# A change to a kernel

A Trainium2 kernel in raw Bass. Each change is traced through the code before it is run; then its result is given, and at the end why.

## The inputs

From the reference program:

~~~python
kernel_name = 'mk_gps_d1_gnn_r8_5b1157'
~~~

The reference program's inputs, by name, type and shape:

~~~text
x: float32 [1250, 768]
src: int32 [40000]
dst: int32 [40000]
edge_type_3: int32 [40000]
L0_gnn_W1: float32 [3, 768, 768]
L0_gnn_q1: float32 [768, 4]
L0_gnn_k1: float32 [768, 4]
L0_gnn_b1: float32 [768]
L0_gnn_W2: float32 [3, 768, 768]
L0_gnn_q2: float32 [768, 1]
L0_gnn_k2: float32 [768, 1]
L0_gnn_b2: float32 [768]
L0_mix_W_qkv: float32 [768, 2304]
L0_mix_b_qkv: float32 [2304]
L0_mix_W_out: float32 [768, 768]
L0_mix_b_out: float32 [768]
L0_ffn_weight_t: int8 [768, 768]
L0_ffn_bias: float32 [768]
~~~

## The kernel

This version passes the check below. Parts that the changes do not touch are left out, as marked.

~~~python
from contextlib import ExitStack
import concourse.bass as bass
from concourse import mybir
F32 = mybir.dt.float32
F16 = mybir.dt.float16
BF16 = mybir.dt.bfloat16
I32 = mybir.dt.int32
I8 = mybir.dt.int8
U16 = mybir.dt.uint16
ALU = mybir.AluOpType
ACT = mybir.ActivationFunctionType
AX = mybir.AxisListType
ds = bass.ds
P = 128
N = 1250
D = 768
E = 40000
R = 3
H = 4
HD = D // H
K6 = D // P
NB = -(-N // P)
NPAD = NB * P
TAIL = N - (NB - 1) * P
WD = 42
WK = WD * R
NW = -(-N // WD)
ND = NW * WD
DB = 3 * WD
NDB = ND // DB
DTAIL = N - (NDB - 1) * DB
ET = 125
NT = E // ET
NP = NT // 2
CW = 384
XH = 2 * HD + 2
# ... lines 37 to 39 left out
EARLY = 5
PARTS = ((0, 6), (6, NDB))
NRG = 4
RG = NPAD // NRG
BIG = -1e30
GW = 2 * DB
NG = ND // GW
M2_0 = 1
KEEP = 12800
WT_TILES = 2 * R * K6
PW = 25
OHS = 4
MAGIC = 12582912.0
def build(nc, x, src, dst, et, W1, q1, k1, b1, W2, q2, k2, b2, Wqkv, bqkv, Wo, bo, wf, bf, W1t, W2t, out):
    ctx = ExitStack()
    with ctx:
        def sem(name):
            return ctx.enter_context(nc.semaphore(name))
        base = 16512
        used = [base]
        def keep(name, shape, dt, size):
            n = size
            for s in shape[1:]:
                n *= s
            t = nc.alloc_sbuf_tensor_at(name, shape, dt, offset=used[0])
            used[0] += -(-n // 32) * 32
            return t
        def place(name, shape, dt, offset):
            return nc.alloc_sbuf_tensor_at(name, shape, dt, offset=base + KEEP + -(-offset // 32) * 32)
        ident = keep("ident", [P, P], F32, 4)
# ... lines 70 to 95 left out
        xt_hi = place("xt_hi", [P, K6, NPAD], F16, 0)
        xt_lo = place("xt_lo", [P, K6, NPAD], F16, 15360)
# ... lines 98 to 100 left out
        X = place("X", [P, NB, D], F32, 67584)
        KF = place("KF", [P, NB, D], F32, 98304)
        V = place("V", [P, NB, K6, P + 1], F32, 129024)
        QF = place("QF", [P, K6, NPAD], F32, 159984)
# ... lines 105 to 126 left out
        hn = [place(f"hn{j}", [P, NDB, CW], F32, 72288 + 15360 * j) for j in range(2)]
        kq2 = place("kq2", [2 * R, NPAD], F32, 82944)
        CT = place("CT", [P, NB, R, ND], U16, 124160)
# ... lines 130 to 196 left out
        ps = ctx.enter_context(nc.psum_tensor("ps", [P, 8, 512], F32))
        ps16 = ps[:, :, :].bitcast(F16)
        def scratch(name, shape, dt):
            return nc.dram_tensor(name, shape, dt, kind="Internal").ap()
# ... lines 201 to 209 left out
        h_d = scratch("h_d", (ND, D), F32)
        y_d = scratch("y_d", (ND, D), F32)
        def sub(t, i):
            v = t[:, ds(i, 1)]
            if len(v.shape) == 2:
                return v
            names = "abcd"[:len(v.shape) - 2]
            return v.rearrange(f"p o {' '.join(names)} -> p (o {names[0]}) {' '.join(names[1:])}")
# ... lines 218 to 225 left out
        tr_done = sem("tr_done")
        th_done = sem("th_done")
        tl_done = sem("tl_done")
# ... lines 229 to 286 left out
        tq_st = sem("tq_st")
        xrh_in = [sem(f"xrh_in{j}") for j in range(2)]
        qb_in = [sem(f"qb_in{j}") for j in range(2)]
        b1_in = sem("b1_in")
        one_done = sem("one_done")
        leak_done = sem("leak_done")
        v_step = sem("v_step")
        x_done = sem("x_done")
        p_done = sem("p_done")
        phi_done = sem("phi_done")
        plo_done = sem("plo_done")
        mm_done = sem("mm_done")
        he_done = sem("he_done")
        hz_step = sem("hz_step")
        hm_step = sem("hm_step")
        hx_step = sem("hx_step")
        hf_done = sem("hf_done")
        h_st = sem("h_st")
        hn_in = [sem(f"hn_in{j}") for j in range(2)]
        pad_done = sem("pad_done")
        kq2_st = sem("kq2_st")
        k2_in = sem("k2_in")
        mb_in = [sem(f"mb_in{j}") for j in range(2)]
        mk2_step = sem("mk2_step")
        q2_in = sem("q2_in")
        x2_in = [sem(f"x2_in{r}") for r in range(R)]
        q2b_in = [sem(f"q2b_in{j}") for j in range(2)]
        ac_in = [sem(f"ac_in{j}") for j in range(2)]
        o_step = sem("o_step")
        ot_out = [sem(f"ot_out{j}") for j in range(2)]
        wf_in = sem("wf_in")
        wf_done = sem("wf_done")
        fx_in = sem("fx_in")
        f_step = sem("f_step")
        fq_done = sem("fq_done")
        f_tr = sem("f_tr")
        f_cp = sem("f_cp")
# ... lines 324 to 327 left out
        def chunks():
            out = [Wqkv[:, D + c * CW:D + (c + 1) * CW] for c in range(4)]
            out += [Wqkv[:, c * CW:(c + 1) * CW] for c in range(2)]
            out += [Wo[:, c * CW:(c + 1) * CW] for c in range(2)]
            out += [W1[r, :, c * CW:(c + 1) * CW] for r in range(R) for c in range(2)]
            return [w.rearrange("(k p) n -> p k n", p=P) for w in out]
        def weights_free(eng, c):
            if c < C_Q:
                eng.wait_ge(g_done, NB * (c + 1))
            elif c < C_O:
                eng.wait_ge(q_done, 3 * NRG * (c - C_Q + 1))
            else:
                eng.wait_ge(g_done, NB * (c - 1))
        CH = chunks()
        def w1_segments():
            out, p = [], 0
            while p < NW // 2:
                def chunk(w):
                    return 2 * w // NB if w < PW else None
                q = p + 1
                while q < NW // 2 and q not in (1, NW // 2 - 1) and (chunk(2 * q), chunk(2 * q + 1)) == (chunk(2 * p), chunk(2 * p + 1)):
                    q += 1
                out.append((p, q, (chunk(2 * p), chunk(2 * p + 1))))
                p = q
            return out
        def window(eng, w, with_tile0=True):
            tile0 = eng.value_load(tabrow[0:1, ds(4 * w, 1)], min_val=0, max_val=NP - 2) if with_tile0 else None
            count = eng.value_load(tabrow[0:1, ds(4 * w + 1, 1)], min_val=2, max_val=NP)
            first = eng.value_load(tabrow[0:1, ds(4 * w + 2, 1)], min_val=0, max_val=NW * NP)
            return tile0, count, first
        def splittable(p1):
            return min(2 * R, min(4 * p1, 2 * PW) // NB + 2)
        def store_xr(sp, m, i, j):
            r, h0 = m // 2, m % 2 * 2
            sp.dma_start(xr_d[h0:h0 + 2, r, ds(i, 1), :, :].rearrange("h o p n -> p (o h) n"),
                         ev[j][:, :, :, :].rearrange("p h s n -> p h (s n)")).then_inc(ev_out[j], 16)
        CH2 = [W2[r, :, c * CW:(c + 1) * CW].rearrange("(k p) n -> p k n", p=P) for r in range(R) for c in range(2)]
        C_Q, C_O, C_X = 4, 6, 8
        C_2 = C_X + 2 * R
        def weights_load(sp, m):
            sp.wait_ge(w_hi_done, C_X + m - 1)
            sp.wait_ge(w_lo_done, C_X + m - 1)
            sp.dma_start(wst[m % 2][:, :, :], CH[C_X + m]).then_inc(w_in[m % 2], 16)
        def load_table(sp, i):
            sp.dma_start(qbc[i % 2][:, :, :], tq_d[:, i % R * H + i // R, :].unsqueeze(0).to_broadcast([P, 2, ND])).then_inc(qb_in[i % 2], 16)
        def load_head(sp, g):
            sp.dma_start(xrh[g % 2][:, :, :, 0:2 * HD].rearrange("p r b n -> p (r b) n"),
                         xr_d[g].rearrange("r b p n -> p (r b) n")).then_inc(xrh_in[g % 2], 16)
        def store_h(sp, h):
            for q, (b0, b1) in enumerate(PARTS):
                sp.wait_ge(hf_done, 2 * h + q + 1)
                sp.dma_start(h_d[b0 * DB:b1 * DB, h * HD:(h + 1) * HD].rearrange("(b p) n -> p b n", p=DB), he_m[0:DB, b0:b1, :]).then_inc(h_st, 16)
        def load_h(sp, hf):
            sp.dma_start(hn[hf][0:DB, :, :], h_d[:, hf * CW:(hf + 1) * CW].rearrange("(b p) n -> p b n", p=DB)).then_inc(hn_in[hf], 16)
        def store_x2(sp, m, i, j):
            r, hf = m // 2, m % 2
            sp.dma_start(x2_d[r, ds(i, 1), :, :].rearrange("o p (s n) -> p (o s) n", s=2)[:, :, hf * CW:(hf + 1) * CW],
                         ev2[j][:, :, :]).then_inc(ev_out[j], 16)
        def load_q2(sp, g):
            sp.dma_start(qb2[g % 2][:, :, :, :].rearrange("p s r d -> p (s r) d"),
                         tq2_d[:, :, g * GW:(g + 1) * GW].rearrange("s r d -> (s r) d").unsqueeze(0).to_broadcast([P, 2 * R, GW])
                         ).then_inc(q2b_in[g % 2], 16)
        def store_y(sp, g):
            for b in range(2):
                sp.wait_ge(o_step, 8 * g + 4 * b + 4)
                sp.dma_start(y_d[(2 * g + b) * DB:(2 * g + b + 1) * DB, :], ot[b][0:DB, :]).then_inc(ot_out[b], 16)
        def stats_of(ss):
            return range(4 * (ss - 3), 4 * (ss - 2)) if ss >= 3 else range(0)
        def quantised_in(ss):
            return ((), (0,), (1,), (2,), (3, 4))[ss]
        def store_out(sp, b):
            rows = DB if b < NDB - 1 else DTAIL
            sp.wait_ge(f_out, 2 * b + 2)
            sp.dma_start(out[b * DB:b * DB + rows, :], fx[0:rows, b, :]).then_inc(fo_st, 16)
        block = ctx.enter_context(nc.Block())
        @block.sync
        def _(sp):
# ... lines 405 to 488 left out
            sp.wait_ge(ct_done, 3 * NW + 2)
            sp.dma_start(b1_bc[:, :], b1.unsqueeze(0).to_broadcast([P, D])).then_inc(b1_in, 16)
            for h in range(H):
                if h >= 2:
                    sp.wait_ge(mm_done, (h - 1) * R * NB + 2)
                loads = ((1,), (), (2,), (3,))[h]
                for r in range(R):
                    i = h * R + r
                    if i >= 2:
                        sp.wait_ge(v_step, 3 * (i - 1) * NB // 2)
                    if i >= 1:
                        load_table(sp, i)
                    if r == 0:
                        for g in loads:
                            load_head(sp, g)
                if h >= 1:
                    store_h(sp, h - 1)
            sp.wait_ge(h_st, 16 * 4)
            sp.wait_ge(mm_done, (H - 1) * R * NB + 2)
            load_h(sp, 0)
            sp.wait_ge(mm_done, H * R * NB + 2)
            for m in range(2):
                sp.dma_start(wst[m][:, :, :], CH2[m]).then_inc(w_in[m], 16)
            store_h(sp, H - 1)
            sp.wait_ge(h_st, 16 * 2 * H)
            load_h(sp, 1)
            sp.wait_ge(kr_out, 2 * NRG)
            sp.dma_start(kq2_d[:, :], kq2[:, :]).then_inc(kq2_st, 16)
            sp.wait_ge(kq2_st, 16)
            for r in range(R):
                sp.dma_start(kbc2[r:WK:R, :], kq2_d[R + r, 0:ND].unsqueeze(0).to_broadcast([WD, ND])).then_inc(k2_in, 16)
            sp.dma_start(qr2[0:NW, :, :], kq2_d[0:R, 0:ND].rearrange("a (w d) -> w a d", d=WD)).then_inc(q2_in, 16)
            def weights_load2(m):
                sp.wait_ge(w_hi_done, C_2 + m - 1)
                sp.wait_ge(w_lo_done, C_2 + m - 1)
                sp.dma_start(wst[m % 2][:, :, :], CH2[m]).then_inc(w_in[m % 2], 16)
            for m in range(2 * R):
                if 2 <= m + 2 < 2 * R:
                    weights_load2(m + 2)
                if m == M2_0 + 3:
                    for j in range(2):
                        sp.wait_ge(ev_out[j], 16 * (R * NB + m * NB // 2) + 16)
                    sp.dma_start(x2[0][:, :, 0:2 * D], x2_d[0].rearrange("b p n -> p b n")).then_inc(x2_in[0], 16)
                with sp.Fori(0, NB // 2) as ii:
# ... lines 533 to 572 left out
        def _(pool):
# ... lines 574 to 584 left out
            pool.wait_ge(consts_done, 3)
            pool.tensor_copy(ident16[:, :], ident[:, :]).then_inc(consts_done, 1)
            pool.iota(wlo[:, :], [[WK - 1, 2]], base=0, channel_multiplier=WK, allow_small_or_imprecise_dtypes=True)
            pool.iota(tix[:, 0, :].rearrange("p (t u) -> p t u", u=2), [[1, NP], [0, 2]], base=1, channel_multiplier=0, allow_small_or_imprecise_dtypes=True)
# ... lines 589 to 591 left out
            def w_lo_part(c):
                pool.wait_ge(w_hi_done, c + 1)
                if c >= 2:
                    weights_free(pool, c - 2)
                pool.tensor_tensor(w_lo[c % 2][:, :, :], wst[c % 2][:, :, :], w_hi[c % 2][:, :, :], ALU.subtract).then_inc(w_lo_done, 1)
            def rstd_part(j, n, mean_var, out, rows=P):
                pool.wait_ge(mv_done, n + 1)
                pool.tensor_tensor(vare[0:rows, j, :], mean_var[0:rows, 1:2], cst[0:rows, 0:1], ALU.add).then_inc(vare_done, 1)
                pool.wait_ge(vare_done, n + 1)
                pool.tensor_tensor(out[0:rows, :], vare[0:rows, j, :], cst[0:rows, 1:2], ALU.pow).then_inc(rstd_done, 1)
# ... lines 602 to 621 left out
            for n in range(K6 * NRG):
                g, p6 = n // K6, n % K6
                pool.wait_ge(y_hi, n + 1)
                pool.tensor_tensor(yt_lo[:, p6, g * RG:(g + 1) * RG], yv[n % 2][:, :], yt_hi[:, p6, g * RG:(g + 1) * RG],
                                   ALU.subtract).then_inc(y_lo, 1)
            w_lo_part(C_X)
            pool.wait_ge(g_free, 6 * NB + 2)
# ... lines 629 to 632 left out
            def xr_lo_part(n, j):
                pool.wait_ge(g_free, 6 * NB + n + 3)
                pool.tensor_tensor(ev[j][:, :, 0, :], xf[j][:, :].rearrange("p (h n) -> p h n", h=2), ev[j][:, :, 1, :], ALU.subtract).then_inc(xl_done, 1)
# ... lines 636 to 693 left out
        def _(act):
            def w_hi_part(c):
                act.wait_ge(w_in[c % 2], 16 * (c // 2 + 1))
                if c >= 2:
                    weights_free(act, c - 2)
                act.activation(w_hi[c % 2][:, :, :], wst[c % 2][:, :, :], ACT.Copy).then_inc(w_hi_done, 1)
# ... lines 700 to 730 left out
            def y_hi_part(n):
                g, p6 = n // K6, n % K6
                act.wait_ge(y_v, n + 1)
                act.activation(yt_hi[:, p6, g * RG:(g + 1) * RG], yv[n % 2][:, :], ACT.Copy).then_inc(y_hi, 1)
            for n in range(K6 * NRG):
                act.wait_ge(y_done, n + 1)
                if n >= 2:
                    act.wait_ge(y_v, n - 1)
                act.activation(rbc[n % 2][:, :], ps[:, 2 + n % 2, 0:RG], ACT.Copy).then_inc(rbc_done, 1)
                if n >= 1:
                    y_hi_part(n - 1)
            y_hi_part(K6 * NRG - 1)
            act.wait_ge(wt_used, WT_TILES)
            act.activation(wqk_hi[:, :, :], ps[:, 4, 0:K6 * 2 * R * H].rearrange("p (k n) -> p k n", k=K6), ACT.Copy).then_inc(wqk_step, 1)
            act.activation(wqk2_hi[:, :, :], ps[:, 5, 0:K6 * 2 * R].rearrange("p (k n) -> p k n", k=K6), ACT.Copy).then_inc(wqk_step, 1)
            for g in range(NRG):
                act.wait_ge(kr_done, g + 1)
                act.activation(kq[:, g * RG:(g + 1) * RG], ps[0:2 * R * H, g, 0:RG], ACT.Copy).then_inc(kr_out, 1)
            act.wait_ge(kc_free, 1)
            act.activation(kcol_leak[:, :, :], kcol[:, :, :], ACT.Copy, scale=0.2).then_inc(kl_done, 1)
            act.sem_inc(ev_out[0], 16)
            act.sem_inc(ev_out[1], 16)
# ... lines 753 to 762 left out
            def xr_hi_part(n, k, j):
                act.wait_ge(ev_out[j], 16 * k + 16)
                act.wait_ge(xl_done, n + 1)
                act.wait_ge(g_done, 6 * NB + n + 1)
                act.activation(ev[j][:, :, 1, :], ps[:, 6 + j, 0:CW].rearrange("p (h n) -> p h n", h=2), ACT.Copy)
                act.activation(xf[j][:, :], ps[:, 6 + j, 0:CW], ACT.Copy).then_inc(g_free, 1)
            split = 2
            for p0, p1, chunk in w1_segments():
                with act.Fori(p0, p1) as wi:
                    for jw in range(2):
# ... lines 773 to 776 left out
                        act.wait_ge(oh_free, first + count + OHS // 2)
                        act.activation(c_row[0:WK, :].rearrange("p (a n) -> p a n", a=3), ps[0:WK, 0:3, 0:ND // 3], ACT.Copy).then_inc(c_free, 1)
                        act.wait_ge(mk_step, 5 * w + 5)
                        act.wait_ge(mb_out[jw], 16 * wi + 16)
# ... lines 781 to 785 left out
                        for g in range(3):
                            act.wait_ge(ct_tr, 3 * w + g + 4)
                            if g < 2:
                                act.activation(CT[:, 4 * g:4 * g + 4, :, ds(w * WD, WD)],
                                               ps[:, 3 + g, 0:4 * WK].rearrange("p (i d r) -> p i r d", i=4, r=R), ACT.Copy).then_inc(ct_done, 1)
                            else:
                                rows = ND - (NB - 1) * P
                                act.activation(CT[:, 8, :, ds(w * WD, WD)], ps[:, 5, 0:WK].rearrange("p (d r) -> p r d", r=R), ACT.Copy)
                                act.activation(CT[0:rows, 9, :, ds(w * WD, WD)],
                                               ps[0:rows, 5, WK:2 * WK].rearrange("p (d r) -> p r d", r=R), ACT.Copy).then_inc(ct_done, 1)
                for m in range(split, splittable(p1)):
                    w_hi_part(C_X + m)
# ... lines 798 to 801 left out
            def head_tail(h, step):
                b0, b1 = PARTS[step // 3]
                if step % 3 == 0:
                    act.wait_ge(hm_step, 2 * h + step // 3 + 1)
                    if h >= 1:
                        act.wait_ge(hf_done, 2 * h)
                    act.activation(he_e[0:DB, b0:b1, :], he_m[0:DB, b0:b1, :], ACT.Relu, scale=-1.0).then_inc(hx_step, 1)
                elif step % 3 == 1:
                    act.wait_ge(hx_step, 6 * h + step)
                    act.activation(he_e[0:DB, b0:b1, :], he_e[0:DB, b0:b1, :], ACT.Exp, scale=-1.0).then_inc(hx_step, 1)
                else:
                    act.activation(he[0:DB, b0:b1, 0:HD], he_m[0:DB, b0:b1, :], ACT.Relu).then_inc(hx_step, 1)
            def head_sums(h):
                act.wait_ge(mm_done, (h + 1) * R * NB + 2)
                if h >= 1:
                    act.wait_ge(hf_done, 2 * h)
                for b0, b1 in PARTS:
                    act.activation(he[0:DB, b0:b1, :].rearrange("p (a b) n -> p a (b n)", b=2), ps[0:DB, b0 // 2:b1 // 2, 0:2 * (HD + 1)],
                                   ACT.Copy).then_inc(he_done, 1)
            def leak(i, ss):
                act.wait_ge(p_done, i * NB + 2 * ss + 2)
                a = i % R * H + i // R
                act.activation(vb[1][:, :], qbc[i % 2][:, 1, :], ACT.Identity, bias=sub(kcol_leak, 2 * ss + 1)[:, a:a + 1]).then_inc(leak_done, 1)
            def pair(i, ss, next_leak, sums_of=None):
                for j in range(2):
                    act.wait_ge(v_step, 3 * (i * NB // 2 + ss) + 2 + j)
                    act.activation(vb[j][:, :], vb[j][:, :], ACT.Exp).then_inc(x_done, 1)
                if sums_of is not None:
                    head_sums(sums_of)
                n = i * NB + 2 * ss
                for j in range(2):
                    act.wait_ge(p_done, n + j + 3)
                    if j == 1 and next_leak is not None:
                        leak(*next_leak)
                    act.wait_ge(mm_done, n + j + 1)
                    act.activation(ph[j][:, 0:ND], pf[j][:, :], ACT.Copy).then_inc(phi_done, 1)
            act.wait_ge(qb_in[0], 16)
            leak(0, 0)
            for h in range(H):
                for r in range(R):
                    i = h * R + r
                    last = NB // 2 - 1
                    if h >= 1 and r == 0:
                        pair(i, 0, (i, 1), h - 1)
                    if h >= 1 and r == 1:
                        for ss in range(last):
                            pair(i, ss, (i, ss + 1))
                            for step in ((0, 1), (2,), (3, 4), (5,))[ss]:
                                head_tail(h - 1, step)
                    else:
                        with act.Fori(1 if h >= 1 and r == 0 else 0, last) as ss:
                            pair(i, ss, (i, ss + 1))
                    if i + 1 < H * R:
                        act.wait_ge(qb_in[(i + 1) % 2], 16 * ((i + 1) // 2 + 1))
                    pair(i, last, (i + 1, 0) if i + 1 < H * R else None)
            head_sums(H - 1)
            def ht_hi(hf):
                with act.Fori(0, NDB // 2) as ii:
                    for j in range(2):
                        n = hf * NDB + 2 * ii + j
                        act.wait_ge(tr_done, 2 * NB + n + 1)
                        act.activation(xt_hi[:, 3 * hf:3 * hf + 3, ds((2 * ii + j) * DB, DB)],
                                       ps[:, j, 0:3 * DB].rearrange("p (k n) -> p k n", k=3), ACT.Copy).then_inc(th_done, 1)
            w_hi_part(C_2)
            ht_hi(0)
            for step in range(6):
                head_tail(H - 1, step)
            ht_hi(1)
            for g in range(NRG):
                act.wait_ge(kr_done, NRG + g + 1)
                act.activation(kq2[:, g * RG:(g + 1) * RG], ps[0:2 * R, g, 0:RG], ACT.Copy).then_inc(kr_out, 1)
            act.wait_ge(kc_free, 2)
            act.activation(kcol_leak[:, :, 0:R], kcol[:, :, 0:R], ACT.Copy, scale=0.2).then_inc(kl_done, 1)
            w_hi_part(C_2 + 1)
            for m in range(2 * R):
                with act.Fori(0, NB // 2) as ii:
                    for j in range(2):
                        n = (2 * R + m) * NB + 2 * ii + j
                        act.wait_ge(ev_out[j], 16 * ((2 * R + m) * NB // 2 + ii) + 16)
                        act.wait_ge(g_done, 6 * NB + n + 1)
                        act.activation(ev2[j][:, 1, :], ps[:, 6 + j, 0:CW], ACT.Copy).then_inc(xr_hi, 1)
                if m + 2 < 2 * R:
                    w_hi_part(C_2 + m + 2)
            def exponentials2(g, r, ss):
                n = U2 + (g * R + r) * NB + 2 * ss
                for j in range(2):
                    act.wait_ge(v_step, V2_0 + 2 * (n - U2 + j) + 2)
                    act.activation(v2[j][:, :], v2[j][:, :], ACT.Exp).then_inc(x_done, 1)
                for j in range(2):
                    act.wait_ge(p_done, n + j + 3)
                    act.wait_ge(mm_done, n + j + 1)
                    act.activation(ph2[j][:, 0:GW], p2[j][:, :], ACT.Copy).then_inc(phi_done, 1)
            def quantised(b):
                act.wait_ge(f_step, 3 * b + 3)
                act.activation(fq[b][0:DB, :], fn[b % 2][0:DB, :], ACT.Identity, bias=cst[0:DB, 2:3]).then_inc(fq_done, 1)
            for g in range(NG):
                for r in range(R):
# ... lines 899 to 901 left out
                    else:
                        for ss in range(NB // 2):
                            exponentials2(g, r, ss)
                            if 1 <= ss <= 3:
                                act.wait_ge(wf_in, 32)
                                k2 = slice(2 * ss - 2, 2 * ss)
                                act.activation(wf16[:, k2, :], wf8[:, k2, :].bitcast(I8), ACT.Copy).then_inc(wf_done, 1)
                            for b in quantised_in(ss):
                                quantised(b)
            def transposed(b):
                act.wait_ge(f_tr, b + 1)
                if b >= 2:
                    act.wait_ge(f_mm, b - 1)
                act.activation(fqt[b % 2][:, :, 0:DB], ps16[:, b % 2, 0:K6 * DB].rearrange("p (k n) -> p k n", k=K6), ACT.Copy).then_inc(f_cp, 1)
            act.wait_ge(wf_done, 3)
            quantised(EARLY)
# ... lines 918 to 922 left out
        def _(dve):
# ... lines 924 to 967 left out
            dve.wait_ge(e_base, 1)
            dve.tensor_tensor(tab[:, 5:6], tab[:, 4:5], tab[:, 0:1], ALU.subtract).then_inc(e_base, 1)
            dve.wait_ge(e_base, 2)
            dve.tensor_scalar(tab[:, 1:2], tab[:, 5:6], 2.0, None, ALU.max).then_inc(e_row, 1)
# ... lines 972 to 977 left out
            def row_stats(src, j, n, mean_var, rows=P):
                for hf in range(2):
                    dve.bn_stats(stat[0:rows, j, hf, :], src[0:rows, hf * CW:(hf + 1) * CW]).then_inc(st_done, 1)
                dve.wait_ge(st_done, 2 * n + 2)
                dve.memset(tick[:, j:j + 1], 0.0)
                dve.bn_aggr(mean_var[0:rows, :], stat[0:rows, j, :, :].rearrange("p a b -> p (a b)")).then_inc(mv_done, 1)
            def lo_half(i, j, hf):
                dve.wait_ge(th_done, 2 * i + hf + 1)
                dve.tensor_tensor(xt_lo[:, 3 * hf:3 * hf + 3, ds(i * P, P)],
                                  ps[:, 2 * j + hf, 0:3 * P].rearrange("p (k n) -> p k n", k=3),
                                  xt_hi[:, 3 * hf:3 * hf + 3, ds(i * P, P)], ALU.subtract).then_inc(tl_done, 1)
# ... lines 989 to 1051 left out
            def invert(g):
                dve.wait_ge(r_step, g + 1)
                dve.reciprocal(rden[:, g * RG:(g + 1) * RG], rden[:, g * RG:(g + 1) * RG]).then_inc(r_step, 1)
# ... lines 1055 to 1087 left out
            def maxima(w, jw):
                dve.wait_ge(mb_done, w + 3)
                dve.wait_ge(mk_step, 5 * w + 10)
                for h in range(H):
                    if h % 2 == 0:
                        if h:
                            dve.wait_ge(mk_step, 5 * w + 10 + h)
                        dve.memset(tick[:, jw:jw + 1], 0.0)
                    dve.tensor_tensor_reduce(out=tt_junk[h % 2][0:WK, :], in0=kbc[0:WK, h, :], in1=mb[jw][0:WK, :], scale=1.0, scalar=2 * BIG,
                                             op0=ALU.subtract, op1=ALU.max, accum_out=mk4[jw][0:WK, h:h + 1]).then_inc(mk_step, 1)
            def keep_maxima(w, jw):
                dve.wait_ge(mk_step, 5 * w + 14)
                dve.tensor_copy(mkt[0:WK, :, ds(w, 1)].rearrange("p h o -> p (h o)"), mk4[jw][0:WK, :]).then_inc(mk_step, 1)
            def one_hots(w, tile0, count, first):
                with dve.Fori(0, count) as jj:
                    slot = (first + jj) % (OHS // 2) * 2
                    t = 2 * (tile0 + jj)
                    dve.wait_ge(oh_free, first + jj + 1)
                    for u in range(2):
                        dve.tensor_scalar(oh_s[0:ET, ds(slot + u, 1), :].rearrange("p o n -> p (o n)"), iota_s[0:ET, :],
                                          srcT[0:ET, ds(t + u, 1)], None, ALU.is_equal)
                        last = dve.tensor_scalar(oh_k[0:ET, ds(slot + u, 1), 0:WK].rearrange("p o n -> p (o n)"), iota_k[0:ET, :],
                                                 keyT[0:ET, ds(t + u, 1)], neg_w[0:ET, ds(w, 1)], ALU.subtract, ALU.is_equal)
                    last.then_inc(oh_rdy, 1)
# ... lines 1112 to 1129 left out
            def softmax_tables(t0, nh, tr_count, q_sem, q_count, mr, qr, al, al2, mx, mx2, tq):
# ... lines 1131 to 1149 left out
                for r in range(R):
                    dve.tensor_tensor(tv[:, 0, r, :, :], qv[:, r, :, :], mx[0:NW, :, :], ALU.subtract).then_inc(t_step, 1)
                    dve.scalar_tensor_tensor(tv[:, 1, r, :, :], qv[:, r, :, :], 0.2, mx[0:NW, :, :], ALU.mult, ALU.subtract).then_inc(t_step, 1)
            softmax_tables(0, H, 1, qr_in, 16, mr, qr, al, al2, mx, mx2, tq)
            dve.wait_ge(g_done, 12 * NB)
# ... lines 1155 to 1157 left out
            def head_z(h):
                if h == 0:
                    dve.wait_ge(b1_in, 16)
                for q, (b0, b_end) in enumerate(PARTS):
                    dve.wait_ge(he_done, 2 * h + q + 1)
                    dve.tensor_scalar(he_z[0:DB, b0:b_end, :], he[0:DB, b0:b_end, HD:HD + 1], 1e-30, None, ALU.max).then_inc(hz_step, 1)
                    dve.wait_ge(hz_step, 4 * h + 2 * q + 1)
                    dve.reciprocal(he_z[0:DB, b0:b_end, :], he_z[0:DB, b0:b_end, :]).then_inc(hz_step, 1)
                    dve.wait_ge(hz_step, 4 * h + 2 * q + 2)
                    if h >= 1:
                        dve.wait_ge(h_st, 32 * h)
                    for b in range(b0, b_end):
                        last = dve.scalar_tensor_tensor(he_m[0:DB, b, :], he[0:DB, b, 0:HD], he_z[0:DB, b, :], b1_bc[0:DB, h * HD:(h + 1) * HD],
                                                        ALU.mult, ALU.add)
                    last.then_inc(hm_step, 1)
            def head_out(h):
                for q, (b0, b1) in enumerate(PARTS):
                    dve.wait_ge(hx_step, 6 * h + 3 * q + 3)
                    dve.scalar_tensor_tensor(he_m[0:DB, b0:b1, :], he_e[0:DB, b0:b1, :], -1.0, he[0:DB, b0:b1, 0:HD], ALU.add, ALU.add).then_inc(hf_done, 1)
            for h in range(H):
                for r in range(R):
# ... lines 1179 to 1186 left out
                            if j == 0:
                                dve.tensor_scalar(vb[j][:, :], qbc[i % 2][:, 1, :], sub(kcol_leak, s)[:, a:a + 1], None, ALU.add).then_inc(v_step, 1)
                                dve.wait_ge(v_step, 3 * (i * NB // 2 + ss) + 1)
                            else:
                                dve.wait_ge(leak_done, i * NB // 2 + ss + 1)
                            dve.scalar_tensor_tensor(vb[j][:, :], qbc[i % 2][:, 0, :], sub(kcol, s)[:, a:a + 1], vb[j][:, :],
                                                     ALU.add, ALU.max).then_inc(v_step, 1)
                        for j in range(2):
                            dve.wait_ge(x_done, n + j + 1)
                            dve.wait_ge(plo_done, n + j + 1)
                            dve.scalar_tensor_tensor(pf[j][:, :], vb[j][:, :], 2.0, CT[:, ds(2 * ss + j, 1), r, :].rearrange("p o n -> p (o n)"),
                                                     ALU.min, ALU.mult).then_inc(p_done, 1)
                    if h >= 1 and r == 0:
                        head_z(h - 1)
                    if h >= 1 and r == 1:
                        head_out(h - 1)
            head_z(H - 1)
            def ht_lo(hf):
                with dve.Fori(0, NDB // 2) as ii:
                    for j in range(2):
                        n = hf * NDB + 2 * ii + j
                        dve.wait_ge(th_done, 2 * NB + n + 1)
                        dve.tensor_tensor(xt_lo[:, 3 * hf:3 * hf + 3, ds((2 * ii + j) * DB, DB)],
                                          ps[:, j, 0:3 * DB].rearrange("p (k n) -> p k n", k=3),
                                          xt_hi[:, 3 * hf:3 * hf + 3, ds((2 * ii + j) * DB, DB)], ALU.subtract).then_inc(tl_done, 1)
            ht_lo(0)
            head_out(H - 1)
            ht_lo(1)
            dve.wait_ge(kc_done, 2)
            dve.tensor_copy(kcol[:, :, 0:R], ps[:, 4, 0:NB * 2 * R].rearrange("p (i n) -> p i n", i=NB)[:, :, R:2 * R]).then_inc(kc_free, 1)
            dve.sem_inc(mk2_step, 4)
            for m in range(2 * R):
                if m == M2_0:
                    dve.wait_ge(k2_in, 48)
                with dve.Fori(0, NB // 2) as ii:
                    for j in range(2):
                        dve.wait_ge(xr_hi, m * NB + 2 * ii + j + 1)
                        dve.tensor_tensor(ev2[j][:, 0, :], ps[:, 6 + j, 0:CW], ev2[j][:, 1, :], ALU.subtract).then_inc(g_free, 1)
                    if M2_0 <= m < M2_0 + 3:
                        for jw in range(2):
                            w = 2 * (NB // 2 * (m - M2_0) + ii) + jw
                            dve.wait_ge(mb_in[jw], 16 * (NB // 2 * (m - M2_0) + ii) + 16)
                            dve.wait_ge(mk2_step, 2 * w + 4)
                            dve.memset(tick[:, jw:jw + 1], 0.0)
                            dve.tensor_tensor_reduce(out=tt_junk2[jw][0:WK, :], in0=kbc2[0:WK, :], in1=mb2[jw][0:WK, :], scale=1.0, scalar=2 * BIG,
                                                     op0=ALU.subtract, op1=ALU.max, accum_out=mk2[jw][0:WK, :]).then_inc(mk2_step, 1)
                            dve.wait_ge(mk2_step, 2 * w + 5)
                            dve.tensor_copy(mkt[0:WK, 0, ds(w, 1)], mk2[jw][0:WK, :]).then_inc(mk2_step, 1)
# ... lines 1235 to 1267 left out
            def quantise(b):
                j = b % 2
                dve.wait_ge(rstd_done, NB + b + 1)
                if b >= 2:
                    dve.wait_ge(fq_done, b - 1)
                dve.tensor_scalar(fn[j][0:DB, :], fx[0:DB, b, :], fmv[0:DB, b, 0:1], frstd[0:DB, b, :], ALU.subtract, ALU.mult).then_inc(f_step, 1)
                dve.wait_ge(f_step, 3 * b + 1)
                dve.tensor_scalar(fn[j][0:DB, :], fn[j][0:DB, :], 50.0, MAGIC, ALU.mult, ALU.add).then_inc(f_step, 1)
                dve.wait_ge(f_step, 3 * b + 2)
                dve.tensor_scalar(fn[j][0:DB, :], fn[j][0:DB, :], MAGIC + 127.0, MAGIC - 128.0, ALU.min, ALU.max).then_inc(f_step, 1)
# ... lines 1278 to 1302 left out
            def block_out(b):
                dve.wait_ge(fb_done, b + 1)
                dve.wait_ge(f_mm, b + 1)
                for hf in range(2):
                    cols = slice(hf * CW, (hf + 1) * CW)
                    dve.scalar_tensor_tensor(fx[0:DB, b, cols], ps[0:DB, 4 + 2 * (b % 2) + hf, 0:CW], 0.02 * 0.01, fx[0:DB, b, cols],
                                             ALU.mult, ALU.add).then_inc(f_out, 1)
# ... lines 1310 to 1314 left out
        def _(pe):
# ... lines 1316 to 1336 left out
            def product(c, t_hi, t_lo, i, bank):
                hi, lo = w_hi[c % 2], w_lo[c % 2]
                for k in range(K6):
                    a_hi, a_lo = t_hi[:, k, ds(i * P, P)], t_lo[:, k, ds(i * P, P)]
                    pe.matmul(ps[:, bank, 0:CW], a_hi, hi[:, k, :], start=(k == 0), stop=False)
                    pe.matmul(ps[:, bank, 0:CW], a_hi, lo[:, k, :], start=False, stop=False)
                    last = pe.matmul(ps[:, bank, 0:CW], a_lo, hi[:, k, :], start=False, stop=(k == K6 - 1))
                return last
# ... lines 1345 to 1414 left out
            def node_columns(hi, lo, n):
                for i in range(NB):
                    o = ps[:, 4, i * n:(i + 1) * n]
                    for k in range(K6):
                        a_hi, a_lo = xt_hi[:, k, i * P:(i + 1) * P], xt_lo[:, k, i * P:(i + 1) * P]
                        pe.matmul(o, a_hi, hi[:, k, :], start=(i == 0 and k == 0), stop=False, skip_group_check=True)
                        pe.matmul(o, a_hi, lo[:, k, :], start=False, stop=False, skip_group_check=True)
                        last = pe.matmul(o, a_lo, hi[:, k, :], start=False, stop=(k == K6 - 1), skip_group_check=True)
                last.then_inc(kc_done, 1)
            def node_rows(hi, lo, n):
                for g in range(NRG):
                    for k in range(K6):
                        for step, (w, t) in enumerate(((hi, xt_hi), (hi, xt_lo), (lo, xt_hi))):
                            last = pe.matmul(ps[0:n, g, 0:RG], w[:, k, :], t[:, k, g * RG:(g + 1) * RG], start=(k == 0 and step == 0),
                                             stop=(k == K6 - 1 and step == 2))
                    last.then_inc(kr_done, 1)
# ... lines 1431 to 1444 left out
                def tile(jj, start, stop):
                    pe.wait_ge(oh_rdy, first + jj + 1)
                    for u in range(2):
                        slot = (first + jj) % (OHS // 2) * 2 + u
                        for q in range(3):
                            last = pe.matmul(ps[:, q, 0:ND // 3], oh_k[0:ET, ds(slot, 1), :].rearrange("p o n -> p (o n)"),
                                             oh_s[0:ET, ds(slot, 1), q * ND // 3:(q + 1) * ND // 3].rearrange("p o n -> p (o n)"),
                                             start=start and u == 0, stop=stop and u == 1, skip_group_check=True)
                    last.then_inc(oh_free, 1)
# ... lines 1454 to 1459 left out
            for p0, p1, chunk in w1_segments():
# ... lines 1461 to 1463 left out
                with pe.Fori(p0, p1) as wi:
                    for jw in range(2):
                        w = 2 * wi + jw
                        after = p1 < NW // 2 or jw == 0
                        if chunk[jw] is not None:
                            for j in range(2):
                                pe.wait_ge(g_free, 6 * NB + 2 * w + j + 1)
                                product(C_X + chunk[jw], xt_hi, xt_lo, 2 * w + j - NB * chunk[jw], 6 + j).then_inc(g_done, 1)
                        if after:
                            _, count, first = window(pe, w + 1, False)
# ... lines 1474 to 1482 left out
            def last_products(v0, v1):
                with pe.Fori(v0, v1) as v:
                    for j in range(2):
                        pe.wait_ge(g_free, 6 * NB + 2 * v + j + 1)
                        product(C_X + 2 * R - 1, xt_hi, xt_lo, 2 * v + j - NB * (2 * R - 1), 6 + j).then_inc(g_done, 1)
            pe.wait_ge(w_lo_done, C_X + 2 * R)
            last_products(PW, PW + 1)
# ... lines 1490 to 1505 left out
                pe.wait_ge(plo_done, n + 3)
                for b in range(NDB):
                    mm = pe.matmul(out[b], pl[j][:, b * DB:b * DB + P], hi, start=False, stop=False, skip_group_check=True)
                mm.then_inc(mm_done, 1)
            for h in range(H):
                pe.wait_ge(xrh_in[h % 2], 16 * (h // 2 + 1))
                if h >= 1:
                    pe.wait_ge(he_done, 2 * h)
                for r in range(R):
                    for s in range(2 if r == 0 else 0):
                        unit_products((h * R + r) * NB + s, h, r, s, s, s == 0)
                    with pe.Fori(1 if r == 0 else 0, NB // 2) as ss:
                        for j in range(2):
                            unit_products((h * R + r) * NB + 2 * ss + j, h, r, 2 * ss + j, j, False)
            pe.wait_ge(he_done, 2 * H)
            for hf in range(2):
                pe.wait_ge(hn_in[hf], 16)
                for b in range(NDB):
                    pe.wait_ge(tl_done, 2 * NB + hf * NDB + b + 3)
                    for k in range(3):
                        last = pe.transpose(ps[:, b % 2, k * DB:(k + 1) * DB], hn[hf][0:DB, b, k * P:(k + 1) * P], ident[0:DB, 0:DB])
                    last.then_inc(tr_done, 1)
            pe.wait_ge(tl_done, 4 * NB + 4)
            pe.wait_ge(pad_done, 1)
            node_rows(wqk2_hi, wqk2_lo, 2 * R)
            node_columns(wqk2_hi, wqk2_lo, 2 * R)
            for m in range(2 * R):
                cc = C_2 + m
                pe.wait_ge(w_lo_done, cc + 1)
                with pe.Fori(0, NB // 2) as ii:
                    for j in range(2):
                        pe.wait_ge(g_free, 12 * NB + m * NB + 2 * ii + j + 1)
                        product(cc, xt_hi, xt_lo, 2 * ii + j, 6 + j).then_inc(g_done, 1)
                if m == 2 * R - 2:
                    pe.wait_ge(mk2_step, 2 * NW + 4)
                    pe.wait_ge(kr_out, 2 * NRG)
                    pe.transpose(ps[0:NW, 0, 0:WK], mkt[0:WK, 0, :], ident[0:WK, 0:WK]).then_inc(t_tr, 1)
            pe.wait_ge(one_done, 4)
            pe.wait_ge(t_step, 16)
            def unit_products2(g, r, s, j, first):
                rows = x2[r]
                def cols(a, b):
                    return rows[:, ds(s, 1), a:b].rearrange("p o n -> p (o n)")
                for b in range(2):
                    bank = 4 * (g % 2) + 2 * b
                    p_hi, p_lo = ph2[j][:, b * DB:b * DB + P], pl2[j][:, b * DB:b * DB + P]
                    for p, off, n1 in ((p_hi, D, 1), (p_hi, 0, 0), (p_lo, D, 1)):
                        start = first and p is p_hi and n1 == 1
                        pe.matmul(ps[:, bank, 0:CW], p, cols(off, off + CW), start=start, stop=False, skip_group_check=True)
                        mm = pe.matmul(ps[:, bank + 1, 0:CW + n1], p, cols(off + CW, off + D + n1), start=start, stop=False, skip_group_check=True)
                mm.then_inc(mm_done, 1)
# ... lines 1557 to 1576 left out
            def ffn_product(b):
                j = b % 2
                pe.wait_ge(f_cp, b + 1)
                if b >= 2:
                    pe.wait_ge(f_out, 2 * (b - 1))
                for hf in range(2):
                    for k in range(K6):
                        mm = pe.matmul(ps[0:DB, 4 + 2 * j + hf, 0:CW], fqt[j][:, k, 0:DB], wf16[:, k, hf * CW:(hf + 1) * CW],
                                       start=(k == 0), stop=(k == K6 - 1))
                mm.then_inc(f_mm, 1)
# ... lines 1587 to 1597 left out
_INS = ["x", "src", "dst", "edge_type_3", "L0_gnn_W1", "L0_gnn_q1", "L0_gnn_k1", "L0_gnn_b1", "L0_gnn_W2", "L0_gnn_q2",
        "L0_gnn_k2", "L0_gnn_b2", "L0_mix_W_qkv", "L0_mix_b_qkv", "L0_mix_W_out", "L0_mix_b_out", "L0_ffn_weight_t",
        "L0_ffn_bias"]
def kernel(**inputs):
# ... lines 1602 to 1607 left out
    for name in _INS:
# ... lines 1609 to 1613 left out
        args.append(nc.dram_tensor(f"in_{name}", a.shape, _mybir.dt.from_np(a.dtype), kind="ExternalInput").ap())
    for name in ("W1", "W2"):
        a = _np.ascontiguousarray(arrays[f"in_L0_gnn_{name}"].transpose(0, 2, 1))
        arrays[f"in_{name}t"] = a
        args.append(nc.dram_tensor(f"in_{name}t", a.shape, F32, kind="ExternalInput").ap())
    out = nc.dram_tensor("out_x", (N, D), F32, kind="ExternalOutput").ap()
# ... lines 1620 to 1623 left out
~~~

## The check

Each version is built for the chip and then run in the instruction-level simulator with its race detector on. The run must end, and the outputs must be finite and agree with the reference within bounds. A version can fail by a data race, a semaphore race, a deadlock, NaN or inf, wrong values, a read of memory that it has not written, or a refusal by the build. The simulator fills memory that was never written with NaN and refuses most reads of bytes that still belong to an earlier tile. The race detector takes semaphore waits and drains, with what follows from them, as order. Queue order serves between TensorE's matmuls and transposes, except in the row-tile case below; on another engine it does not order a compute instruction's write after an earlier compute instruction's read, whatever the distance. It also counts as data races, when nothing orders them, two engines on one PSUM bank and 32-partition quadrant, reads included; two matmuls from different row tiles of one tiling mode into one bank and quadrant; and two Pool instructions in which different Q7 cores both read or both write the same 16 partitions, the cores being counted from each operand's start partition. A wait on an engine's compute instruction covers its earlier compute instructions. Most reads of SBUF or PSUM bytes last written under another tensor's name are refused, padding included.

## Change 1, to the kernel above

~~~diff
--- before.py
+++ after.py
@@ -373,12 +373,13 @@
         def load_head(sp, g):
             sp.dma_start(xrh[g % 2][:, :, :, 0:2 * HD].rearrange("p r b n -> p (r b) n"),
                          xr_d[g].rearrange("r b p n -> p (r b) n")).then_inc(xrh_in[g % 2], 16)
-        def store_h(sp, h):
-            for q, (b0, b1) in enumerate(PARTS):
+        def store_h(sp, h, parts=(0, 1)):
+            for q in parts:
+                b0, b1 = PARTS[q]
                 sp.wait_ge(hf_done, 2 * h + q + 1)
                 sp.dma_start(h_d[b0 * DB:b1 * DB, h * HD:(h + 1) * HD].rearrange("(b p) n -> p b n", p=DB), he_m[0:DB, b0:b1, :]).then_inc(h_st, 16)
-        def load_h(sp, hf):
-            sp.dma_start(hn[hf][0:DB, :, :], h_d[:, hf * CW:(hf + 1) * CW].rearrange("(b p) n -> p b n", p=DB)).then_inc(hn_in[hf], 16)
+        def load_h(sp, hf, b0, b1):
+            sp.dma_start(hn[hf][0:DB, b0:b1, :], h_d[b0 * DB:b1 * DB, hf * CW:(hf + 1) * CW].rearrange("(b p) n -> p b n", p=DB)).then_inc(hn_in[hf], 16)
         def store_x2(sp, m, i, j):
             r, hf = m // 2, m % 2
             sp.dma_start(x2_d[r, ds(i, 1), :, :].rearrange("o p (s n) -> p (o s) n", s=2)[:, :, hf * CW:(hf + 1) * CW],
@@ -505,13 +506,14 @@
                     store_h(sp, h - 1)
             sp.wait_ge(h_st, 16 * 4)
             sp.wait_ge(mm_done, (H - 1) * R * NB + 2)
-            load_h(sp, 0)
+            load_h(sp, 0, 0, NDB)
             sp.wait_ge(mm_done, H * R * NB + 2)
             for m in range(2):
                 sp.dma_start(wst[m][:, :, :], CH2[m]).then_inc(w_in[m], 16)
-            store_h(sp, H - 1)
-            sp.wait_ge(h_st, 16 * 2 * H)
-            load_h(sp, 1)
+            for q in range(2):
+                store_h(sp, H - 1, (q,))
+                sp.wait_ge(h_st, 16 * (2 * H - 1 + q))
+                load_h(sp, 1, *PARTS[q])
             sp.wait_ge(kr_out, 2 * NRG)
             sp.dma_start(kq2_d[:, :], kq2[:, :]).then_inc(kq2_st, 16)
             sp.wait_ge(kq2_st, 16)
@@ -856,12 +858,11 @@
                     pair(i, last, (i + 1, 0) if i + 1 < H * R else None)
             head_sums(H - 1)
             def ht_hi(hf):
-                with act.Fori(0, NDB // 2) as ii:
-                    for j in range(2):
-                        n = hf * NDB + 2 * ii + j
-                        act.wait_ge(tr_done, 2 * NB + n + 1)
-                        act.activation(xt_hi[:, 3 * hf:3 * hf + 3, ds((2 * ii + j) * DB, DB)],
-                                       ps[:, j, 0:3 * DB].rearrange("p (k n) -> p k n", k=3), ACT.Copy).then_inc(th_done, 1)
+                for b in range(NDB):
+                    n = hf * NDB + b
+                    act.wait_ge(tr_done, 2 * NB + n + 1)
+                    act.activation(xt_hi[:, 3 * hf:3 * hf + 3, b * DB:(b + 1) * DB],
+                                   ps[:, n % 4, 0:3 * DB].rearrange("p (k n) -> p k n", k=3), ACT.Copy).then_inc(th_done, 1)
             w_hi_part(C_2)
             ht_hi(0)
             for step in range(6):
@@ -1202,13 +1203,12 @@
                         head_out(h - 1)
             head_z(H - 1)
             def ht_lo(hf):
-                with dve.Fori(0, NDB // 2) as ii:
-                    for j in range(2):
-                        n = hf * NDB + 2 * ii + j
-                        dve.wait_ge(th_done, 2 * NB + n + 1)
-                        dve.tensor_tensor(xt_lo[:, 3 * hf:3 * hf + 3, ds((2 * ii + j) * DB, DB)],
-                                          ps[:, j, 0:3 * DB].rearrange("p (k n) -> p k n", k=3),
-                                          xt_hi[:, 3 * hf:3 * hf + 3, ds((2 * ii + j) * DB, DB)], ALU.subtract).then_inc(tl_done, 1)
+                for b in range(NDB):
+                    n = hf * NDB + b
+                    dve.wait_ge(th_done, 2 * NB + n + 1)
+                    dve.tensor_tensor(xt_lo[:, 3 * hf:3 * hf + 3, b * DB:(b + 1) * DB],
+                                      ps[:, n % 4, 0:3 * DB].rearrange("p (k n) -> p k n", k=3),
+                                      xt_hi[:, 3 * hf:3 * hf + 3, b * DB:(b + 1) * DB], ALU.subtract).then_inc(tl_done, 1)
             ht_lo(0)
             head_out(H - 1)
             ht_lo(1)
@@ -1521,9 +1521,12 @@
             for hf in range(2):
                 pe.wait_ge(hn_in[hf], 16)
                 for b in range(NDB):
-                    pe.wait_ge(tl_done, 2 * NB + hf * NDB + b + 3)
+                    if hf == 1 and b == PARTS[1][0]:
+                        pe.wait_ge(hn_in[1], 32)
+                    n = hf * NDB + b
+                    pe.wait_ge(tl_done, 2 * NB + n + 1)
                     for k in range(3):
-                        last = pe.transpose(ps[:, b % 2, k * DB:(k + 1) * DB], hn[hf][0:DB, b, k * P:(k + 1) * P], ident[0:DB, 0:DB])
+                        last = pe.transpose(ps[:, n % 4, k * DB:(k + 1) * DB], hn[hf][0:DB, b, k * P:(k + 1) * P], ident[0:DB, 0:DB])
                     last.then_inc(tr_done, 1)
             pe.wait_ge(tl_done, 4 * NB + 4)
             pe.wait_ge(pad_done, 1)
~~~

### Trace

1. The hunks, in order.
- `store_h` takes `parts`; each part still waits on `hf_done` and adds 16 to `h_st`.
- `load_h` takes a block range `b0:b1`; each call adds 16 to `hn_in[hf]`.
- The sync queue loads half 0 whole. For half 1 it stores part 0, waits on `h_st`, loads part 0, then repeats this for part 1.
- `ht_hi` (ScalarE) is unrolled and reads PSUM bank `n % 4` instead of `j`.
- `ht_lo` (VectorE) is changed likewise.
- TensorE writes bank `n % 4`, waits on `tl_done` at `2 * NB + n + 1`, and adds `hn_in[1] >= 32` at block 6.

2. Constants. N=1250 and P=128 give NB=10. WD=42 gives NW=30, ND=1260, DB=126 and NDB=10. PARTS is (0,6),(6,10). With H=4, HD=192 and CW=384, half 1 holds heads 2 and 3.

3. Does the new `tl_done` threshold free the right bank? Before, block n waited for 20+n+3 with two banks, so block n-2 had to be subtracted. The closing wait `4 * NB + 4` = 44 covers 20 subtractions, so the count on entry is 24. After block m the count is 25+m. Now n=0 to 3 wait for 21 to 24, which the entry count meets. Block n=4 waits for 25, met when block 0 is subtracted. Block n=10 waits for 31, which is block 6, in bank 2; 10 % 4 is 2. Block n=19 waits for 40, which is block 15, in bank 3. The threshold is right for a distance of four.

4. Do the three engines agree on the bank, and do any two meet in one? All use `n = hf * NDB + b` and `n % 4`. ScalarE waits `tr_done` 20+n+1 and VectorE waits `th_done` 20+n+1, so within one block the order is write, read, read. TensorE reuses the bank only after VectorE's subtraction, which follows ScalarE's copy. The Trainium skill's PSUM page makes even two reads from different engines collide on one bank and quadrant; this chain keeps them apart.

5. Are banks 2 and 3 free on entry? The head sums live in `ps[0:DB, b0 // 2:b1 // 2, ...]`, which are banks 0 to 4. TensorE waits `he_done` at `2 * H` = 8 before the first transpose, so both parts of head 3 have been copied out. Afterwards `node_rows` writes banks 0 to 3, behind `tl_done` 44, when all twenty blocks have been read. Nothing collides.

6. Do the static column slices cover what the loop covered? The loop ran 2*ii+j over 0 to 9; `b` runs over 0 to 9, ending at 9*126 to 1260. The slices and the counts per block are the same.

7. The `h_st` counts. Heads 0 to 2 issue six stores, for 96 in all. For q=0, `store_h(sp, 3, (0,))` waits `hf_done` 7 and makes the total 112; the wait is 16*(8-1+0) = 112. At that moment only seven stores have been issued, so 112 means every one has landed. For q=1 the wait is 128, all eight. Rows 0 to 755 of heads 2 and 3 are therefore in `h_d` before the first load, and rows 756 to 1259 before the second. These waits are sound.

8. Can the queues block one another? TensorE at n=10 needs the load of part 0, which needs `hf_done` 7 from `head_out(H - 1)`. VectorE runs that after `ht_lo(0)`, which needs only half 0's blocks. ScalarE runs `head_tail` after `ht_hi(0)`. TensorE finishes half 0 with thresholds up to 20+9+1 = 30, met by block 5. No cycle appears. Every consumer of block 16 waits behind `hn_in[1]` 32, which the second load supplies.

9. Now `hn_in[1]`. Before, one DMA raised it to 16. Now two do:
`load_h(sp, 1, *PARTS[q])` ... `.then_inc(hn_in[hf], 16)`.
TensorE waits `pe.wait_ge(hn_in[hf], 16)` before block 0 and `pe.wait_ge(hn_in[1], 32)` before block 6. Can the value 16 come from anything but the first load? Between the two loads the sync queue waits for `hf_done` 8 and then `h_st` 128. `hf_done` 8 is VectorE's second part of `head_out`, fed by `hx_step` from ScalarE; neither reads `hn[1]` nor waits on TensorE's transposes of it. `h_st` counts stores only. Nothing waits for `hn_in[1]` to reach 16 before the second load is issued.

10. Could issue order on the same queue settle it? The Trainium skill's DMA page says completion is not first-in first-out per issuing engine, and that two transfers in flight on one semaphore can fill the count between them before the earlier has landed. With 126 partitions outermost the page's rule picks 14 engines, so each transfer posts 2 at once and 14 as engines finish. If both are in flight, part of load 0 plus part of load 1 can reach 16 while blocks of part 0 are missing. The second load could also finish first and meet 16 alone.

11. Does TensorE's wait come before the second issue by some other chain? TensorE reaches block n=10 after `tl_done` 30 or less, then stops at `hn_in[1]`. The second issue depends on `head_out` part 1 and a store. VectorE's `head_out` comes before `ht_lo(1)`, so it needs no block of half 1. The wait and the second increment are unordered on the printed code.

12. Contrast with the other shared counters nearby: `k2_in` takes three DMAs and is waited on only at 48. `h_st` at 112 or 128 is the full total issued. Only the new wait at 16 is an intermediate value with a second transfer possibly in flight.

13. Does loading part 0 of `hn[1]` earlier overwrite the head buffers? Where `he`, `he_e` and `he_m` are placed is in left-out lines, so this stays open and carries no weight.

14. Weighing. The bank rotation, counts, rows and progress hold. The fault is the partial wait on `hn_in[1]`: either load's increments can meet 16, which on the rules of the check is a semaphore race. The unordered read of `hn[1]` by the transposes is its consequence and would be a data race behind it. The forecast is that the semaphore race is reported first.

Verdict before the run: it fails with a semaphore race (chance of passing: 14 in 100).

### Result

The version failed with a semaphore race.

~~~text
SemaphoreRace: SP (I-995) increments semaphore 196:hn_in1 from 16 to 32 and is not ordered after PE (I-22864)'s wait for it >= 16, which can be met by SP (I-991) (incremented it to 16) and also by this update: on hardware the wait may pass after either.
~~~

## Trying a fix

Steps 9 to 12 found it: I-991 is the load of part 0, I-995 that of part 1, and I-22864 is TensorE's wait for `hn_in1` at 16. A repair must order part 1's increment after the counted one; a sync wait at 16 does so without another semaphore.

~~~diff
--- before.py
+++ after.py
@@ -514,4 +514,6 @@
                 store_h(sp, H - 1, (q,))
                 sp.wait_ge(h_st, 16 * (2 * H - 1 + q))
+                if q == 1:
+                    sp.wait_ge(hn_in[1], 16)
                 load_h(sp, 1, *PARTS[q])
             sp.wait_ge(kr_out, 2 * NRG)
~~~

The second load now follows the full first count, so its increment to 32 comes after what TensorE's wait at 16 counted. The first load depends on nothing behind the new wait, so no deadlock arises, and no count changes. The remaining risk is a hidden data race: part 0 of `hn[1]` now lands while VectorE may still be in `head_out` part 1, and the places of `he`, `he_e` and `he_m` are not printed. Chance of passing: 82 in 100.

The patched version passed the check.

The run confirms that the race on `hn_in1` is gone and that no second fault hid behind it; the patched version was not run on a chip. The patch cures the fault: the second load is issued after the first has landed. The try's "must" is too strict: ordering part 1's increment after TensorE's wait at 16, or giving part 1 a semaphore of its own, would also answer the message. The later sync work queues behind the new wait. The four-bank rotation and the split stores and loads stay.

## Why change 1 failed

By the message and the check, a wait for at least a count must not be one that a later, unordered increment can also meet. An uncounted increment is safe when ordered after the wait, or after the increments that the wait counted. Before the change, `hn_in[1]` had one DMA and one full count.

A chip can be harmed where two DMAs are in flight on one semaphore: the Trainium skill's DMA page says that they can fill each other's count, leaving stale data. No run shown here measures how often this happens.

The trace in hindsight. The forecast before the run was right, and by the true cause. Steps 9 to 11 decided it. Step 10's k = 14 holds, but its last sentence does not. Both loads use the same 14 engines, and on each one the second load's increment lands after the first load's data and increment, so the second cannot finish first. What could meet 16 early, were both loads in flight, is the mixture: the 4 posted at once and 12 from engines that are done, while other engines still owe data of part 0. Step 12 overlooks `sp.wait_ge(h_st, 16 * 4)`, an intermediate value waited on with six stores issued. That wait is safe, because head 2's stores follow VectorE's own wait for `h_st` at 64 in `head_z(2)`, and so follow the increments counted. Steps 3 and 7 recount correctly (24 on entry, 112 and 128). The patched version keeps the four-bank rotation and the `h_st` waits, so the doubts of steps 3 to 8 are settled for the check. Step 13 rested on left-out lines; the patched version still loads part 0 early, so that load too passed the check. The data race named in step 14 as a consequence is gone as well, because the second load can no longer help to meet the first count.

To carry over. When one DMA is split into two on the same semaphore and an engine waits for the first count alone, check whether the second is ordered after that wait, or after the first has landed; if neither holds, the second can help meet that wait.
